# A change to a kernel

A Trainium2 kernel in raw Bass. Each change is traced through the code before it is run; then its result is given, and at the end why.

## The inputs

The reference program's inputs, by name, type and shape:

~~~text
x: float32 [4, 1024, 256]
ctx_2048: float32 [4, 77, 512]
mask_BxS2_ik0: int32 [4, 77]
L0_attn_Wq: float32 [256, 256]
L0_attn_bq: float32 [256]
L0_attn_Wk: float32 [256, 256]
L0_attn_bk: float32 [256]
L0_attn_Wv: float32 [256, 256]
L0_attn_bv: float32 [256]
L0_attn_Wo: float32 [256, 256]
L0_attn_bo: float32 [256]
L0_attn_ln_g: float32 [256]
L0_attn_ln_b: float32 [256]
L0_xattn_b: float32 [1]
L0_ffn_router_w: float32 [256, 8]
L0_ffn_up_w: float32 [8, 256, 1024]
L0_ffn_down_w: float32 [8, 1024, 256]
~~~

## The kernel

This version passes the check below. Parts that the changes do not touch are left out, as marked.

~~~python
import math
from contextlib import ExitStack
import concourse.bass as bass
from concourse import mybir
F32 = mybir.dt.float32
F16 = mybir.dt.float16
BF16 = mybir.dt.bfloat16
I32 = mybir.dt.int32
ALU = mybir.AluOpType
ACT = mybir.ActivationFunctionType
AX_X = mybir.AxisListType.X
SUM = bass.bass_isa.ReduceOp.add
P = 128
B, N, C = 4, 1024, 256
CC = C // P
TB = N // P
NT = B * TB
LH, LD = 16, 16
HPC = P // LD
XH, XD = 8, 32
XPC = P // XD
KEYS = 77
# ... lines 23 to 25 left out
SLOTS = 256
# ... lines 27 to 30 left out
UBANKS = 4
# ... lines 32 to 41 left out
MASKED = -1e30
# ... lines 43 to 53 left out
HT = TB // HALVES
KG = 4
# ... lines 56 to 82 left out
def bank_uses():
    tr, sm, big = {}, {}, {}
    def use(table, *key):
        table[key] = len(table)
# ... lines 87 to 92 left out
    for s in range(STEPS):
        a, after = first_tile(s), first_tile(s + 1)
        c0, c1, c2, c3, c4 = (chain_tile(s, d) for d in range(5))
# ... lines 96 to 101 left out
        if c0 is not None:
            use(tr, "q", c0)
        if a is not None:
            use(big, "qkv", a)
# ... lines 106 to 113 left out
        if c0 is not None:
            use(sm, "out", c0)
# ... lines 116 to 120 left out
        if closing(s) is not None:
            use(sm, "kb", closing(s))
# ... lines 123 to 128 left out
            use(sm, "rt", c4)
        if closing(s) is not None:
            for c in range(CC):
                use(sm, "st", closing(s), c)
        for half in range(HALVES):
            b, i = divmod(s - HALF_STEPS[half], TB + 1)
            if i == 1 and 0 <= b < B:
                use(sm, "pos", b, half)
# ... lines 137 to 142 stand in the diff
    slots = nc.dram_tensor("slot_records", [EXP * CAP, REC], I32, kind="Internal").ap()
    with ExitStack() as all_:
        def keep(name, shape, dt):
            return all_.enter_context(nc.sbuf_tensor(name, shape, dt))
        k = {
            "wu": keep("w_up", [P, EXP, 2, CC, HID], F16),
            "wd": keep("w_down", [P, EXP, 2, HC, C], F16),
            "wpow": keep("w_pow", [P, 2 * EXP], F32),
# ... lines 151 to 161 left out
def attention(nc, k, rows, acc, slots, x, ctx, mask, Wq, bq, Wk, bk, Wv, bv, Wo, bo, ln_g, ln_b, xb, router, up, down):
    st = ExitStack()
    with st:
        def sb(name, shape, dt=F32):
            return st.enter_context(nc.sbuf_tensor(name, shape, dt))
        def ps(name, shape, dt=F32):
            return st.enter_context(nc.psum_tensor(name, shape, dt))
        def sem(name):
            return st.enter_context(nc.semaphore(name))
        ident, ones, nhalf, counted = k["ident"], k["ones"], k["nhalf"], k["counted"]
        QK = sb("QK", [P, TB, 2 * C])
        V = sb("V", [P, TB, CC, P + 1])
# ... lines 174 to 179 left out
        wqkv = sb("wqkv", [P, CC, 3 * C])
        woT = sb("woT", [P, CC, C])
        bias = sb("bias", [P, 3 * C])
        cvec = sb("cvec", [P, C])
        xT = sb("xinT", [P, CC, P])
# ... lines 185 to 190 left out
        bsel = sb("bsel", [P, HPC])
        state = sb("state", [P, CC, P + HPC])
# ... lines 193 to 198 left out
        pr = sb("pr", [P, XH, KEYS])
        pT = sb("pT", [P, FCH, P])
        rw = sb("rw", [P, CC, EXP])
        gb = sb("gb", [P, 2, CC])
        bcol = sb("bcol", [P, 1])
        kmx = sb("kmx", [P, C])
        kdiag = sb("kdiag", [P, CC, P])
        km2 = sb("km2", [P, CC])
# ... lines 207 to 212 stand in the diff
        rstd = sb("rstd", [P, 3, 4])
        xm = sb("xm", [P, 2, XH])
        xmb = sb("xmb", [P, 2, XH])
        xr8 = sb("xr8", [P, 2, XH])
        L = sb("L", [P, TB, EXP])
        lm = sb("lm", [P, TB])
        le = sb("le", [P, TB, EXP])
        cmpa = sb("cmpa", [P, HT, EXP, EXP], BF16)
# ... lines 221 to 225 left out
        before = sb("before", [P, P])
# ... lines 227 to 243 left out
        w_nat = QK[:, :, :].rearrange("p t c -> p (t c)")[:, 0:4 * CC * C].rearrange("p (w o c) -> p w o c", w=4, o=CC)
        slots_init = k["wu"][:, 0].rearrange("p s c h -> p (s c h)").bitcast(I32).rearrange("p (s w) -> p s w", w=REC)
        zeros = k["wu"][:, 1].rearrange("p s c h -> p (s c h)").bitcast(F32)[:, 0:C]
        spare = QK[:, :, :].rearrange("p t c -> p (t c)")
# ... lines 248 to 257 left out
        made, table_step = sem("made"), sem("table_step")
        setup_loaded, setup_loaded2 = sem("setup_loaded"), sem("setup_loaded2")
        consts, zeros_ready, zeros_stored = sem("consts"), sem("zeros_ready"), sem("zeros_stored")
        slots_made, slots_cleared = sem("slots_made"), sem("slots_cleared")
        xa_loaded = [sem(f"xa_loaded{i}") for i in range(2)]
        xres_loaded = [sem(f"xres_loaded{i}") for i in range(2)]
        acc_stored = [sem(f"acc_stored{i}") for i in range(3)]
        rows_stored = [sem(f"rows_stored{i}") for i in range(2)]
        scattered = [sem(f"scattered{h}") for h in range(HALVES)]
        ctx_loaded, mask_loaded, w_loaded, vx_loaded = sem("ctx_loaded"), sem("mask_loaded"), sem("w_loaded"), sem("vx_loaded")
        tr_ready, tr_copied = sem("tr_ready"), sem("tr_copied")
        sm_ready, sm_free = sem("sm_ready"), sem("sm_free")
# ... lines 270 to 277 stand in the diff
        mv_ready = [sem(f"mv_ready{i}") for i in range(3)]
        ve_ready = [sem(f"ve_ready{i}") for i in range(3)]
        rstd_ready = [sem(f"rstd_ready{i}") for i in range(3)]
        z_ready, x1_ready, x2_ready = sem("z_ready"), sem("x1_ready"), sem("x2_ready")
        xm_ready, xmb_ready, p_ready, xr8_ready, r2_ready = (
            sem("xm_ready"), sem("xmb_ready"), sem("p_ready"), sem("xr8_ready"), sem("r2_ready"))
        hi_ready, lo_ready = sem("hi_ready"), sem("lo_ready")
        route_step, le_shift, le_ready, counted_ready = sem("route_step"), sem("le_shift"), sem("le_ready"), sem("counted_ready")
        records_step, records_ready = sem("records_step"), sem("records_ready")
        wsq_ready, wstep, wsc_ready, whi_ready, w_split = (
            sem("wsq_ready"), sem("wstep"), sem("wsc_ready"), sem("whi_ready"), sem("w_split"))
# ... lines 289 to 293 left out
        def tr_bank(key):
            return trans[TR[key] % 2]
        def sm_bank(key):
            return small[SM[key] % 2]
        def big_bank(key):
            return big[BIG[key] % 2]
        def staging(n):
            if n < 2 * EXP - 1:
                return k["wd"][:, EXP - 1].rearrange("p s c h -> p (s c h)").bitcast(F32)
            return V[:, :, :, :].rearrange("p t c m -> p (t c m)")[:, 0:CC * HID]
        block = st.enter_context(nc.Block())
        @block.sync
        def _(sp):
# ... lines 307 to 310 left out
            for w, vec in enumerate((bq, bk, bv)):
                sp.dma_start(bias[:, w * C:(w + 1) * C], vec.partition_broadcast(P)).then_inc(setup_loaded2, 16)
# ... lines 313 to 320 left out
            def load_residual(g):
                if g >= 2:
                    sp.wait_ge(sm_free, SM["wo", g - 2] + 1)
                sp.dma_start(XRES[:, g % 2, :], x_in[g]).then_inc(xres_loaded[g % 2], 16)
            def load_context(b):
                if b >= 1:
                    sp.wait_ge(sm_ready, SM["kt", b - 1, CC - 1] + 1)
# ... lines 328 to 330 left out
            def load_values(b):
                if b == 0:
                    sp.wait_ge(consts, CONST_STEPS)
                else:
                    sp.wait_ge(sm_ready, SM["pv", TB * b - 1] + 1)
                for c, p, h, key, n in SEGMENTS:
                    sp.dma_start(vx[p:p + n, c, h - SPAN[c][0], 0:XD], ctx[b, key:key + n, C + h * XD:C + (h + 1) * XD]).then_inc(vx_loaded, 16)
# ... lines 338 to 347 left out
            def load_piece(n):
# ... lines 349 to 353 left out
                src = (up_in, down_in)[n % 2][n // 2]
                sp.dma_start(staging(n).rearrange("p (c h) -> p c h", c=src.shape[1]), src).then_inc(w_loaded, 16)
# ... lines 356 to 385 left out
        def _(pool):
            n = [0]
            def done(ins):
                n[0] += 1
                ins.then_inc(consts, 1)
# ... lines 391 to 395 left out
            done(pool.memset(V[:, :, :, P:P + 1], 1.0))
# ... lines 397 to 409 left out
            for tile, heads, d in ((hsel, XPC, XD), (bsel, HPC, LD)):
# ... lines 411 to 415 left out
            for c in range(CC):
                done(pool.tensor_copy(state[:, c, P:P + HPC], bsel[:, :]))
# ... lines 418 to 433 left out
            def inverse_deviation(kind, g):
                pool.wait_ge(mv_ready[kind], g + 1)
                at = g % 4
                pool.tensor_scalar(ve[:, kind, at:at + 1], mv[:, kind, at, 1:2], LN_EPS, None, ALU.add).then_inc(ve_ready[kind], 1)
                pool.wait_ge(ve_ready[kind], g + 1)
                pool.tensor_tensor(rstd[:, kind, at:at + 1], ve[:, kind, at:at + 1], nhalf[:, 0:1], ALU.pow).then_inc(rstd_ready[kind], 1)
            def residual_bias(g):
                pool.wait_ge(xres_loaded[g % 2], 16 * (g // 2 + 1))
                if g == 0:
                    pool.wait_ge(sm_free, SM["cv", CC - 1] + 1)
                pool.tensor_tensor(XRES[:, g % 2, :], XRES[:, g % 2, :], cvec[:, :], ALU.add).then_inc(xc_ready, 1)
            def second_residual(g):
                pool.wait_ge(x1_ready, g + 1)
                pool.wait_ge(sm_free, SM["pv", g] + 1)
                pool.tensor_tensor(X2[:, g % 3, :], X2[:, g % 3, :], X1[:, g % 3, :], ALU.add).then_inc(r2_ready, 1)
            def mask_row(b):
                pool.wait_ge(mask_loaded, 16 * (b + 1))
                pool.tensor_scalar(mrow[:, :], mint[:, :], -1.0, 1.0, ALU.mult, ALU.add).then_inc(mask_step, 1)
                pool.wait_ge(mask_step, b + 1)
                if b >= 1:
                    pool.wait_ge(big_ready, BIG["lg", TB * b - 1] + 1)
                for h in range(XPC):
                    ins = pool.tensor_scalar(mbf[:, h, :], mrow[:, :], MASKED, None, ALU.mult)
                ins.then_inc(mask_ready, 1)
# ... lines 458 to 462 left out
            for s in range(STEPS):
                c0, c1, c3, c4 = (chain_tile(s, d) for d in (0, 1, 3, 4))
# ... lines 465 to 467 left out
                if c0 is not None:
                    inverse_deviation(0, c0)
# ... lines 470 to 499 left out
        def _(act):
            for w in range(4):
                for o in range(CC):
                    act.wait_ge(tr_ready, TR["w", w, o] + 1)
                    dst = wqkv[:, :, w * C + o * P:w * C + (o + 1) * P] if w < 3 else woT[:, :, o * P:(o + 1) * P]
                    act.activation(dst, tr_bank(("w", w, o))[:, 0:CC, :], ACT.Copy).then_inc(tr_copied, 1)
            def copy_turned(dst, kind, g, scale=1.0):
                act.wait_ge(tr_ready, TR[kind, g] + 1)
                act.activation(dst[:, :, :], tr_bank((kind, g))[:, 0:CC, :], ACT.Copy, scale=scale).then_inc(tr_copied, 1)
            def copy_probs(kind, g):
                rows_, at, n = (P, 0, 4) if kind == "pa" else (FLAT - 4 * P, 4, 1)
                act.wait_ge(tr_ready, TR[kind, g] + 1)
                if g >= 1:
                    act.wait_ge(sm_ready, SM["pv", g - 1] + 1)
                act.activation(pT[0:rows_, at:at + n, :], tr_bank((kind, g))[0:rows_, 0:n, :], ACT.Copy).then_inc(tr_copied, 1)
# ... lines 515 to 520 left out
            def split_high(n):
                act.wait_ge(wsc_ready, n + 1)
                act.activation(high_place(n), staging(n), ACT.Copy, scale=wsc[:, 0:1]).then_inc(whi_ready, 1)
            def shares(b, half):
                act.wait_ge(le_shift, HALVES * b + half + 1)
                at = slice(HT * half, HT * (half + 1))
                act.activation(le[:, at, :], le[:, at, :], ACT.Exp).then_inc(le_ready, 1)
            copy_turned(xT, "x", 0)
            for s in range(STEPS):
                a, after = first_tile(s), first_tile(s + 1)
                c0, c1, c2, c3, c4 = (chain_tile(s, d) for d in range(5))
                if c1 is not None:
# ... lines 533 to 538 stand in the diff
                    copy_turned(xT, "x", after)
                for half in range(HALVES):
                    b, i = divmod(s - HALF_STEPS[half] - 1, TB + 1)
                    if i == 0 and 0 <= b < B:
                        shares(b, half)
                if a is not None:
                    act.wait_ge(qs_ready, a + 1)
                    act.activation(QK[:, a % TB, 0:C], QK[:, a % TB, 0:C], ACT.Exp).then_inc(qe_ready, 1)
                n, odd = divmod(s - FIRST_PIECE, 2)
                if odd == 1 and 0 <= n < 2 * EXP:
                    split_high(n)
                if c3 is not None:
                    copy_probs("pa", c3)
                    copy_probs("pb", c3)
# ... lines 553 to 562 stand in the diff
                    act.wait_ge(x2_ready, c4 + 1)
                    if c4 >= 2:
                        act.wait_ge(rows_stored[c4 % 2], 16 * (c4 // 2))
                    act.activation(XR[:, c4 % 2, 0:C], X2[:, c4 % 3, :], ACT.Copy, scale=XSCALE).then_inc(hi_ready, 1)
                    copy_turned(x2T, "x2", c4)
                if c2 is not None:
                    act.wait_ge(big_free, BIG["lg", c2] + 1)
                    act.activation(pr[:, :, :], pr[:, :, :], ACT.Exp).then_inc(p_ready, 1)
# ... lines 571 to 573 left out
        def _(dve):
            def small_wait(key):
                dve.wait_ge(sm_ready, SM[key] + 1)
                return sm_bank(key)
            dve.wait_ge(setup_loaded2, 16 * 8)
            dve.wait_ge(consts, ONES_MADE)
            for c in range(CC):
                dve.tensor_scalar(kdiag[:, c, :], ones[:, :], gb[:, 1, c:c + 1], None, ALU.mult).then_inc(lnbb_ready, 1)
            for c in range(CC):
                cv = small_wait(("cv", c))
                dve.tensor_tensor(cvec[:, c * P:(c + 1) * P], cv[:, 0:P], cvec[:, c * P:(c + 1) * P], ALU.add).then_inc(sm_free, 1)
            for c in range(CC):
                dve.tensor_scalar(woT[:, c, :], woT[:, c, :], gb[:, 0, c:c + 1], None, ALU.mult).then_inc(woT_ready, 1)
            def scale(n):
                at = k["wpow"][:, n:n + 1]
                norm2 = small_wait(("nm", n))
                dve.tensor_scalar(wcl[:, :], norm2[:, 0:1], 1e-30, None, ALU.max).then_inc(sm_free, 1)
                dve.wait_ge(sm_free, SM["nm", n] + 1)
                dve.tensor_scalar(wcl[:, :].bitcast(I32), wcl[:, :].bitcast(I32), 1, EXPONENT, ALU.logical_shift_right, ALU.bitwise_and).then_inc(wstep, 1)
                dve.wait_ge(wstep, 3 * n + 1)
                dve.tensor_scalar(at, wcl[:, :], ROOT_BIAS, None, ALU.mult).then_inc(wstep, 1)
# ... lines 595 to 597 left out
                dve.tensor_scalar(wsc[:, :], wrp[:, :], WTARGET, None, ALU.mult).then_inc(wsc_ready, 1)
            def split_low(n):
# ... lines 600 to 602 left out
                dve.scalar_tensor_tensor(out=at[:, 1, :], in0=staging(n), scalar=wsc[:, 0:1], in1=at[:, 0, :],
                                         op0=ALU.mult, op1=ALU.subtract).then_inc(w_split, 1)
            def sums(kind, g, src):
                dve.bn_stats(stat[:, kind, g % 2, :], src).then_inc(stat_ready[kind], 1)
            def moments(kind, g):
                dve.wait_ge(stat_ready[kind], g + 1)
                dve.bn_aggr(mv[:, kind, g % 4, :], stat[:, kind, g % 2, :]).then_inc(mv_ready[kind], 1)
            def norm(kind, g, tile, ready):
                dve.wait_ge(rstd_ready[kind], g + 1)
                dve.tensor_scalar(tile, tile, mv[:, kind, g % 4, 0:1], rstd[:, kind, g % 4:g % 4 + 1], ALU.subtract, ALU.mult).then_inc(ready, 1)
            def key_blocks(b):
                for c in range(CC):
                    kt = small_wait(("kt", b, c))
                    dve.tensor_tensor(kbd[:, c, :, :], kt[:, 0:KEYS].unsqueeze(1).to_broadcast([P, XPC, KEYS]),
                                      hsel[:, :].unsqueeze(2).to_broadcast([P, XPC, KEYS]), ALU.mult).then_inc(sm_free, 1)
            def take_qkv(g):
# ... lines 619 to 630 stand in the diff
                    dve.wait_ge(kmx_ready, g)
                    dve.tensor_tensor(kmx[:, :], kmx[:, :], QK[:, i, C:2 * C], ALU.max).then_inc(kmx_ready, 1)
                dve.wait_ge(qm_ready, g + 1)
                dve.tensor_tensor(q3, q3, qm[:, g % 2, :].unsqueeze(2).to_broadcast([P, LH, LD]), ALU.subtract).then_inc(qs_ready, 1)
            def key_maximum(b):
                km = small_wait(("km", b))
                dve.tensor_reduce(km2[:, :], km[:, 0:C].rearrange("p (c t) -> p c t", c=CC), AX_X, ALU.max).then_inc(sm_free, 1)
                dve.wait_ge(sm_free, SM["km", b] + 1)
                for c in range(CC):
# ... lines 640 to 658 stand in the diff
                Lh, lmh = L[:, at, :], lm[:, at]
                lj = Lh.unsqueeze(2).to_broadcast([P, HT, EXP, EXP])
                le_ = Lh.unsqueeze(3).to_broadcast([P, HT, EXP, EXP])
                r0 = ROUTE_STEPS * (HALVES * b + half)
                dve.tensor_reduce(lmh, Lh, AX_X, ALU.max).then_inc(route_step, 1)
                dve.tensor_tensor(cmpa[:, :, :, :], lj, le_, ALU.is_gt).then_inc(route_step, 1)
                dve.tensor_tensor(cmpb[:, :, :, :], lj, le_, ALU.is_equal).then_inc(route_step, 1)
                dve.wait_ge(route_step, r0 + 1)
                dve.tensor_tensor(le[:, at, :], Lh, lmh.unsqueeze(2).to_broadcast([P, HT, EXP]), ALU.subtract).then_inc(le_shift, 1)
                dve.wait_ge(route_step, r0 + 3)
                dve.tensor_tensor(cmpb[:, :, :, :], cmpb[:, :, :, :], lower[:, :, :].unsqueeze(1).to_broadcast([P, HT, EXP, EXP]), ALU.mult).then_inc(route_step, 1)
                dve.wait_ge(route_step, r0 + 4)
                dve.tensor_tensor(cmpa[:, :, :, :], cmpa[:, :, :, :], cmpb[:, :, :, :], ALU.add).then_inc(route_step, 1)
                dve.wait_ge(route_step, r0 + 5)
                dve.tensor_reduce(rk[:, at, :], cmpa[:, :, :, :], AX_X, ALU.add).then_inc(route_step, 1)
                dve.wait_ge(route_step, r0 + 6)
                dve.tensor_scalar(counted[:, :, 1:HT + 1].rearrange("p e t -> p t e"), rk[:, at, :], float(TOPK), None, ALU.is_lt).then_inc(route_step, 1)
                dve.tensor_tensor(eqs[:, :, :, :], rk[:, at, :].unsqueeze(2).to_broadcast([P, HT, TOPK, EXP]),
                                  jc[:, :, :].unsqueeze(1).to_broadcast([P, HT, TOPK, EXP]), ALU.is_equal).then_inc(route_step, 1)
                dve.wait_ge(route_step, r0 + 7)
                dve.tensor_tensor_scan(cum[:, :, :].rearrange("p e t -> p (e t)"), reset[:, :, :].rearrange("p e t -> p (e t)"),
                                       counted[:, :, :].rearrange("p e t -> p (e t)"), 0.0, ALU.mult, ALU.add).then_inc(route_step, 1)
                dve.wait_ge(route_step, r0 + 9)
                dve.tensor_copy(counted[:, :, 0], cum[:, :, HT]).then_inc(counted_ready, 1)
            def gates(b, half):
# ... lines 684 to 686 left out
                dve.scalar_tensor_tensor(out=le[:, at, :], in0=rk[:, at, :], scalar=float(TOPK), in1=le[:, at, :],
                                         op0=ALU.is_lt, op1=ALU.mult).then_inc(route_step, 1)
                dve.wait_ge(route_step, r0 + 10)
                dve.tensor_reduce(gsum[:, 0, at], le[:, at, :], AX_X, ALU.add).then_inc(route_step, 1)
                pos = small_wait(("pos", b, half))[:, 0:EXP * HT].rearrange("p (e t) -> p e t", e=EXP)
                dve.tensor_tensor(posx[:, :, :], pos, ebase[:, :].unsqueeze(2).to_broadcast([P, EXP, HT]), ALU.add).then_inc(sm_free, 1)
                dve.wait_ge(route_step, r0 + 11)
                dve.reciprocal(gsum[:, 1, at], gsum[:, 0, at]).then_inc(route_step, 1)
                dve.wait_ge(sm_free, SM["pos", b, half] + 1)
                dve.tensor_tensor(prods[:, :, :, :], eqs[:, :, :, :], posx[:, :, :].rearrange("p e t -> p t e").unsqueeze(2).to_broadcast([P, HT, TOPK, EXP]),
                                  ALU.mult).then_inc(route_step, 1)
                dve.wait_ge(route_step, r0 + 12)
                dve.tensor_tensor(le[:, at, :], le[:, at, :], gsum[:, 1, at].unsqueeze(2).to_broadcast([P, HT, EXP]), ALU.mult).then_inc(route_step, 1)
                dve.wait_ge(route_step, r0 + 13)
                dve.tensor_reduce(posf[:, :, :], prods[:, :, :, :], AX_X, ALU.add).then_inc(route_step, 1)
# ... lines 702 to 704 left out
                dve.tensor_tensor(prods[:, :, :, :], eqs[:, :, :, :], le[:, at, :].unsqueeze(2).to_broadcast([P, HT, TOPK, EXP]), ALU.mult).then_inc(route_step, 1)
                dve.tensor_copy(posi[:, half, :], posf[:, :, :].rearrange("p t j -> p (t j)")).then_inc(records_step, 1)
                dve.tensor_scalar(recs[:, half, :, :, 0], tokbase[:, :].unsqueeze(2).to_broadcast([P, HT, TOPK]), float(b * N + half * HT * P), None,
                                  ALU.add).then_inc(records_step, 1)
                dve.wait_ge(route_step, r0 + 16)
                dve.wait_ge(records_step, 2 * (HALVES * b + half + 1))
                dve.tensor_reduce(recs[:, half, :, :, 1].bitcast(F32), prods[:, :, :, :], AX_X, ALU.add).then_inc(records_ready, 1)
            def tile_tables():
                n = [0]
                def done(ins):
                    n[0] += 1
                    ins.then_inc(table_step, 1)
# ... lines 717 to 719 left out
                dve.tensor_scalar(steps[:, :], iof[:, 0:PER], float(SLOTS), None, ALU.mult).then_inc(table_step, 1)
# ... lines 721 to 723 left out
                dve.tensor_scalar(fac[:, 0, :], wp[:, :, 0], 1.0 / (XSCALE * WTARGET), None, ALU.mult).then_inc(table_step, 1)
                dve.scalar_tensor_tensor(out=fac[:, 2, :], in0=wp[:, :, 0], scalar=1.0 / (HTARGET * WTARGET),
                                         in1=wp[:, :, 1], op0=ALU.mult, op1=ALU.mult).then_inc(table_step, 1)
                dve.wait_ge(table_step, 2)
                dve.tensor_scalar(fac[:, 1, :], iv[:, :, 0], HTARGET, None, ALU.mult).then_inc(table_step, 1)
                n[0] = 5
                counts = small_wait(("cnt",))
                done(dve.tensor_tensor(cmpt[:, :, :], counts[:, 0:EXP].unsqueeze(2).to_broadcast([P, EXP, PER]),
                                       steps[:, :].unsqueeze(1).to_broadcast([P, EXP, PER]), ALU.is_gt))
                done(dve.tensor_reduce(tiles[:, :], cmpt[:, :, :], AX_X, ALU.add))
                done(dve.tensor_tensor_scan(endt[:, :], ones[:, 0:EXP], tiles[:, :], 0.0, ALU.mult, ALU.add))
                done(dve.tensor_tensor(past[:, :, 1:EXP], iof[:, 0:ETILES].unsqueeze(2).to_broadcast([P, ETILES, EXP - 1]),
                                       endt[:, 0:EXP - 1].unsqueeze(1).to_broadcast([P, ETILES, EXP - 1]), ALU.is_ge))
                done(dve.tensor_reduce(te[:, :], past[:, :, 1:EXP + 1], AX_X, ALU.add))
                done(dve.tensor_tensor(hot[:, :, :], past[:, :, 0:EXP], past[:, :, 1:EXP + 1], ALU.subtract))
                done(dve.tensor_tensor(start[:, :], endt[:, :], tiles[:, :], ALU.subtract))
                done(dve.scalar_tensor_tensor(out=first[:, :], in0=start[:, :], scalar=-float(SLOTS), in1=expert_slot[:, :], op0=ALU.mult, op1=ALU.add))
                done(dve.tensor_tensor(parts[:, :, :], hot[:, :, :], first[:, :].unsqueeze(1).to_broadcast([P, ETILES, EXP]), ALU.mult))
                done(dve.tensor_reduce(slot_sum[:, :], parts[:, :, :], AX_X, ALU.add))
                done(dve.scalar_tensor_tensor(out=k["tile_slot"][:, :], in0=iof[:, :], scalar=float(SLOTS), in1=slot_sum[:, :], op0=ALU.mult, op1=ALU.add))
                done(dve.tensor_copy(k["tile_expert"][:, :], te[:, :]))
                for f, dst in enumerate((k["up_scale"], k["h_scale"], k["y_scale"])):
                    done(dve.tensor_tensor(parts[:, :, :], hot[:, :, :], fac[:, f, :].unsqueeze(1).to_broadcast([P, ETILES, EXP]), ALU.mult))
                    done(dve.tensor_reduce(dst[:, :], parts[:, :, :], AX_X, ALU.add))
            for s in range(STEPS):
                a = first_tile(s)
                c0, c1, c2, c3, c4 = (chain_tile(s, d) for d in range(5))
                n, odd = divmod(s - FIRST_PIECE, 2)
                piece = n if odd == 1 and 0 <= n < 2 * EXP else None
                close = closing(s)
# ... lines 754 to 758 left out
                if close is not None:
                    key_maximum(close)
# ... lines 761 to 766 left out
                if c0 is not None:
                    o = small_wait(("out", c0))[:, 0:CC * (P + HPC)].rearrange("p (c m) -> p c m", c=CC)
                    rd = rden[:, c0 % 2, :].rearrange("p (c h) -> p c h", c=CC)
                    dve.reciprocal(rd, o[:, :, P:P + HPC]).then_inc(rden_ready, 1)
                if c0 is not None:
                    dve.wait_ge(rden_ready, c0 + 1)
                    dve.tensor_tensor(Z[:, :].rearrange("p (c h d) -> p c h d", c=CC, h=HPC),
                                      o[:, :, 0:P].rearrange("p c (h d) -> p c h d", h=HPC),
                                      rd.unsqueeze(3).to_broadcast([P, CC, HPC, LD]), ALU.mult).then_inc(sm_free, 1)
                if c1 is not None:
# ... lines 777 to 780 left out
                    dve.tensor_tensor(X1[:, c1 % 3, :], y[:, 0:C], XRES[:, c1 % 2, :], ALU.add).then_inc(sm_free, 1)
                if c0 is not None:
                    dve.wait_ge(sm_free, SM["out", c0] + 1)
                    sums(0, c0, Z[:, :])
                if c1 is not None:
                    dve.wait_ge(sm_free, SM["wo", c1] + 1)
                    sums(1, c1, X1[:, c1 % 3, :])
                if c0 is not None:
                    moments(0, c0)
                if c1 is not None:
                    moments(1, c1)
                if close is not None:
                    shift_keys(close)
                if c4 is not None:
                    norm(2, c4, X2[:, c4 % 3, :], x2_ready)
                if c2 is not None:
                    lg = big_bank(("lg", c2))[:, LOGIT0:LOGIT0 + XH * KEYS].rearrange("p (h k) -> p h k", h=XH)
                    dve.wait_ge(big_ready, BIG["lg", c2] + 1)
                    dve.tensor_reduce(xm[:, c2 % 2, :], lg, AX_X, ALU.max).then_inc(xm_ready, 1)
                if c0 is not None:
                    norm(0, c0, Z[:, :], z_ready)
                if c2 is not None:
                    dve.wait_ge(xm_ready, c2 + 1)
                    dve.tensor_scalar(xmb[:, c2 % 2, :], xm[:, c2 % 2, :], bcol[:, 0:1], None, ALU.add).then_inc(xmb_ready, 1)
                if c1 is not None:
                    norm(1, c1, X1[:, c1 % 3, :], x1_ready)
                if c2 is not None:
# ... lines 808 to 810 left out
                    dve.scalar_tensor_tensor(out=pr[:, :, :], in0=lg, scalar=bcol[:, 0:1],
                                             in1=xmb[:, c2 % 2, :].unsqueeze(2).to_broadcast([P, XH, KEYS]),
                                             op0=ALU.add, op1=ALU.subtract).then_inc(big_free, 1)
                if c3 is not None:
                    o = small_wait(("pv", c3))[:, 0:XH * (XD + 1)].rearrange("p (h m) -> p h m", h=XH)
                    dve.reciprocal(xr8[:, c3 % 2, :].unsqueeze(2), o[:, :, XD:XD + 1]).then_inc(xr8_ready, 1)
                if c4 is not None:
                    dve.wait_ge(hi_ready, c4 + 1)
                    dve.wait_ge(x2_ready, c4 + 1)
                    dve.scalar_tensor_tensor(out=XR[:, c4 % 2, C:2 * C], in0=X2[:, c4 % 3, :], scalar=XSCALE, in1=XR[:, c4 % 2, 0:C],
                                             op0=ALU.mult, op1=ALU.subtract).then_inc(lo_ready, 1)
                if c3 is not None:
# ... lines 823 to 825 left out
                    dve.tensor_tensor(X2[:, c3 % 3, :].rearrange("p (h d) -> p h d", h=XH), o[:, :, 0:XD],
                                      xr8[:, c3 % 2, :].unsqueeze(2).to_broadcast([P, XH, XD]), ALU.mult).then_inc(sm_free, 1)
                if c4 is not None:
                    lg8 = small_wait(("rt", c4))
                    dve.tensor_copy(L[:, c4 % TB, :], lg8[:, 0:EXP]).then_inc(sm_free, 1)
                if close is not None:
                    build_state(close)
# ... lines 833 to 851 left out
        def _(pe):
            def turn_into(key):
                pe.wait_ge(tr_copied, TR[key] - 1)
                return tr_bank(key)
            def turn(kind, g, src):
                dst = turn_into((kind, g))
                for c in range(CC):
                    ins = pe.transpose(dst[:, c, :], src[:, c * P:(c + 1) * P], ident[:, :])
                ins.then_inc(tr_ready, 1)
            def small_into(key):
                pe.wait_ge(sm_free, SM[key] - 1)
                return sm_bank(key)
# ... lines 864 to 869 stand in the diff
            for w in range(4):
                for o in range(CC):
                    use = TR["w", w, o]
                    if use >= 2:
                        pe.wait_ge(tr_copied, use - 1)
                    for c in range(CC):
                        ins = pe.transpose(trans[use % 2][:, c, :], w_nat[:, w, o, c * P:(c + 1) * P], ident[:, :])
                    ins.then_inc(tr_ready, 1)
# ... lines 878 to 881 left out
            for half in range(CC):
                for c in range(CC):
                    ins = pe.matmul(sm_bank(("cv", half))[:, 0:P], kdiag[:, c, :], woT[:, c, half * P:(half + 1) * P],
                                    start=(c == 0), stop=(c == CC - 1))
                ins.then_inc(sm_ready, 1)
            for s in range(STEPS):
                a, after = first_tile(s), first_tile(s + 1)
                c0, c1, c2, c3, c4 = (chain_tile(s, d) for d in range(5))
                close = closing(s)
                b, i = divmod(s - TB - 2, TB + 1)
                if i == 0 and 0 <= b < B:
                    pe.wait_ge(ctx_loaded, 16 * (b + 1))
                    for c in range(CC):
                        pe.transpose(small_into(("kt", b, c))[:, 0:KEYS], ctx_sb[:, c * P:(c + 1) * P], ident[0:KEYS, 0:KEYS]).then_inc(sm_ready, 1)
                if c1 is not None:
                    pe.wait_ge(z_ready, c1 + 1)
                    turn("z", c1, Z[:, :])
                if c0 is not None:
                    pe.wait_ge(qe_ready, c0 + 1)
                    turn("q", c0, QK[:, c0 % TB, 0:C])
                if a is not None:
                    pe.wait_ge(tr_copied, TR["x", a] + 1)
                    dst = big_into(("qkv", a))
                    for c in range(CC):
                        pe.matmul(dst[:, 0:2 * C], xT[:, c, :], wqkv[:, c, 0:2 * C], start=(c == 0), stop=(c == CC - 1))
                    for c in range(CC):
                        ins = pe.matmul(dst[:, 2 * C:3 * C], xT[:, c, :], wqkv[:, c, 2 * C:3 * C], start=(c == 0), stop=(c == CC - 1))
                    ins.then_inc(big_ready, 1)
                if close is not None:
                    pe.wait_ge(kmx_ready, TB * (close + 1))
                    dst = small_into(("km", close))
                    for c in range(CC):
                        ins = pe.transpose(dst[:, c * P:(c + 1) * P], kmx[:, c * P:(c + 1) * P], ident[:, :])
                    ins.then_inc(sm_ready, 1)
                n, odd = divmod(s - FIRST_PIECE, 2)
                if odd == 1 and 0 <= n < 2 * EXP:
                    pe.wait_ge(wsq_ready, n + 1)
                    pe.matmul(small_into(("nm", n))[:, 0:1], ones[:, :], wsq[:, 0:1], start=True, stop=True).then_inc(sm_ready, 1)
                if c2 is not None:
                    pe.wait_ge(x1_ready, c2 + 1)
                    turn("x1", c2, X1[:, c2 % 3, :])
                if after is not None:
                    pe.wait_ge(xa_loaded[after % 2], 16 * (after // 2 + 1))
                    turn("x", after, XA[:, after % 2, :])
# ... lines 926 to 932 stand in the diff
                    ins.then_inc(sm_ready, 1)
                if c1 is not None:
                    pe.wait_ge(tr_copied, TR["z", c1] + 1)
                    if c1 == 0:
                        pe.wait_ge(woT_ready, CC)
                    dst = small_into(("wo", c1))
                    for c in range(CC):
                        ins = pe.matmul(dst[:, 0:C], zT[:, c, :], woT[:, c, :], start=(c == 0), stop=(c == CC - 1))
                    ins.then_inc(sm_ready, 1)
                if c3 is not None:
                    pe.wait_ge(p_ready, c3 + 1)
                    flat = pr[:, :, :].rearrange("p h k -> p (h k)")
                    for kind, chunks in (("pa", range(4)), ("pb", range(4, FCH))):
                        dst = turn_into((kind, c3))
                        for c in chunks:
                            n = min(P, FLAT - c * P)
                            ins = pe.transpose(dst[0:n, c % 4, :], flat[:, c * P:c * P + n], ident[:, :])
                        ins.then_inc(tr_ready, 1)
                if close is not None:
                    pe.wait_ge(kdiag_ready, CC * (close + 1))
                    pe.matmul(small_into(("kb", close))[:, 0:C], ones[:, :], kdiag[:, :, :].rearrange("p c t -> p (c t)"),
                              start=True, stop=True).then_inc(sm_ready, 1)
                if c2 is not None:
                    pe.wait_ge(tr_copied, TR["x1", c2] + 1)
                    if c2 % TB == 0:
                        pe.wait_ge(sm_free, SM["kt", c2 // TB, CC - 1] + 1)
                        pe.wait_ge(mask_ready, c2 // TB + 1)
                    logits = big_into(("lg", c2))
                    for c in range(CC):
                        dst = logits[:, LOGIT0 + c * XPC * KEYS:LOGIT0 + (c + 1) * XPC * KEYS]
                        pe.matmul(dst, x1T[:, c, :], kbd[:, c, :, :].rearrange("p h k -> p (h k)"), start=True, stop=False)
                        ins = pe.matmul(dst, one16[:, :], mbf[:, :, :].rearrange("p h k -> p (h k)"), start=False, stop=True)
                    ins.then_inc(big_ready, 1)
                if c3 is not None:
# ... lines 967 to 969 left out
                    dst = small_into(("pv", c3))
                    for c, (h0, h1) in enumerate(SPAN):
                        n = min(P, FLAT - c * P)
                        ins = pe.matmul(dst[:, h0 * (XD + 1):h1 * (XD + 1)], pT[0:n, c, :],
                                        vx[0:n, c, 0:h1 - h0, :].rearrange("p h d -> p (h d)"),
                                        start=(c == 0), stop=(c == FCH - 1), skip_group_check=True)
                    ins.then_inc(sm_ready, 1)
                if c4 is not None:
                    pe.wait_ge(x2_ready, c4 + 1)
                    turn("x2", c4, X2[:, c4 % 3, :])
                    pe.wait_ge(tr_copied, TR["x2", c4] + 1)
                    dst = small_into(("rt", c4))
                    for c in range(CC):
# ... lines 983 to 989 stand in the diff
                        dst = small_into(("st", close, c))
                        for i in range(TB):
                            if c == 0 and i % (TB // KG) == 0:
                                pe.wait_ge(ke_ready, KG * close + i * KG // TB + 1)
                            ins = pe.matmul(dst[:, 0:P + 1], QK[:, i, C + c * P:C + (c + 1) * P], V[:, i, c, :], start=(i == 0), stop=(i == TB - 1))
                        ins.then_inc(sm_ready, 1)
                for half in range(HALVES):
                    b, i = divmod(s - HALF_STEPS[half], TB + 1)
                    if i == 1 and 0 <= b < B:
                        pe.wait_ge(counted_ready, HALVES * b + half + 1)
                        dst = small_into(("pos", b, half))[:, 0:EXP * HT]
                        pe.matmul(dst, before[:, :], counted[:, :, 1:HT + 1], start=True, stop=False)
                        pe.matmul(dst, ones[:, :], cum[:, :, 0:HT], start=False, stop=True).then_inc(sm_ready, 1)
            pe.matmul(small_into(("cnt",))[:, 0:EXP], ones[:, :], counted[:, :, 0], start=True, stop=True).then_inc(sm_ready, 1)
def experts(nc, k, rows, acc, slots):
    st = ExitStack()
    with st:
        def sb(name, shape, dt=F32):
            return st.enter_context(nc.sbuf_tensor(name, shape, dt))
        def ps(name, shape, dt=F32):
            return st.enter_context(nc.psum_tensor(name, shape, dt))
        def sem(name):
            return st.enter_context(nc.semaphore(name))
        rec = sb("rec", [P, RING, SB, REC], I32)
        xg = sb("xg", [P, 2, SB, ROW // 2])
        xT = sb("xT", [P, 2, 2 * CC, SLOTS], F16)
# ... lines 1016 to 1024 left out
        rec_loaded = [sem(f"rec_loaded{i}") for i in range(RING)]
        xg_loaded = [sem(f"xg_loaded{i}") for i in range(2)]
        y_added = [sem(f"y_added{i}") for i in range(2)]
        xt_ready, xt_copied, up_ready, gelu_ready = sem("xt_ready"), sem("xt_copied"), sem("up_ready"), sem("gelu_ready")
        hh_ready, hl_ready, down_ready, y_ready = sem("hh_ready"), sem("hl_ready"), sem("down_ready"), sem("y_ready")
        gate_ready, table_loaded = sem("gate_ready"), sem("warm_ready")
        block = st.enter_context(nc.Block())
# ... lines 1032 to 1045 left out
        def _(pool):
# ... lines 1047 to 1054 left out
            def result(t):
# ... lines 1056 to 1058 left out
                for j in range(SB):
                    pool.indirect_dma_start(acc, bass.IndirectOffsetOnAxis(ap=rec[:, t % RING, j, 0:1], axis=0),
                                            y[:, t % 2, j, :], None, compute_op=ALU.add).then_inc(y_added[t % 2], 16)
# ... lines 1062 to 1072 left out
        def _(pe):
            def row_transposes(t):
# ... lines 1075 to 1077 left out
                for q in range(2 * CC):
                    for j in range(SB):
                        ins = pe.transpose(xtile(t)[:, q, j * P:(j + 1) * P], xg[:, t % 2, j, q * P // 2:(q + 1) * P // 2].bitcast(F16), k["ident16"][:, :])
                ins.then_inc(xt_ready, 1)
            def expert_of(t):
                return pe.value_load(k["tile_expert"][0:1, t:t + 1], min_val=0, max_val=EXP - 1)
            def up_products(t):
# ... lines 1085 to 1087 left out
                for g in range(NG):
# ... lines 1089 to 1091 left out
                    for i in range(GRP):
                        m = (GRP * g + i) * P
                        n = 0
                        for c in range(CC):
                            for ws, xs in ((0, 0), (0, 1), (1, 0)):
                                ins = pe.matmul(psu[use % UBANKS][:, i * SLOTS:(i + 1) * SLOTS], w[:, ws, c, m:m + P], xT[:, t % 2, xs * CC + c, :],
                                                start=(n == 0), stop=(n == 3 * CC - 1))
                                n += 1
                    ins.then_inc(up_ready, 1)
            def down_products(t):
# ... lines 1102 to 1104 left out
                for j in range(SB):
# ... lines 1106 to 1108 left out
                    for c in range(HC):
                        for hs, ws in ((0, 0), (0, 1), (1, 0)):
                            ins = pe.matmul(ytile(t)[:, j, :], (hh, hl)[hs][:, t % 2, c, j * P:(j + 1) * P], w[:, ws, c, :],
                                            start=(n == 0), stop=(n == 3 * HC - 1))
                            n += 1
                    ins.then_inc(down_ready, 1)
# ... lines 1115 to 1124 left out
        def _(act):
# ... lines 1126 to 1133 left out
            def results(t):
# ... lines 1135 to 1138 left out
                for j in range(SB):
                    act.activation(y[:, t % 2, j, :], ytile(t)[:, j, :], ACT.Copy, scale=gate[:, t % 2, j:j + 1]).then_inc(y_ready, 1)
# ... lines 1141 to 1146 left out
        def _(dve):
            def take_rows(t):
# ... lines 1149 to 1151 left out
                dve.tensor_copy(xT[:, t % 2, :, :], xtile(t)).then_inc(xt_copied, 1)
# ... lines 1153 to 1155 left out
                dve.tensor_scalar(gate[:, t % 2, :], rec[:, t % RING, :, 1].bitcast(F32), k["y_scale"][:, t:t + 1], None, ALU.mult).then_inc(gate_ready, 1)
            def halves(t):
                if t >= 2:
                    dve.wait_ge(down_ready, SB * (t - 1))
                for g in range(NG):
# ... lines 1161 to 1164 left out
                    dve.tensor_scalar(hi, h[:, use % UBANKS, :], k["h_scale"][:, t:t + 1], None, ALU.mult).then_inc(hh_ready, 1)
# ... lines 1166 to 1174 left out
def last_norm(nc, k, acc, out):
    st = ExitStack()
    with st:
        def sem(name):
            return st.enter_context(nc.semaphore(name))
# ... lines 1180 to 1263 left out
~~~

## The check

Each version is built for the chip and then run in the instruction-level simulator with its race detector on. The run must end, and the outputs must be finite and agree with the reference within bounds. A version can fail by a data race, a semaphore race, a deadlock, NaN or inf, wrong values, a read of memory that it has not written, or a refusal by the build. The simulator fills memory that was never written with NaN and refuses most reads of bytes that still belong to an earlier tile.

## Change 1, to the kernel above

~~~diff
--- before.py
+++ after.py
@@ -137,6 +137,7 @@
     use(sm, "cnt")
     return tr, sm, big
 TR, SM, BIG = bank_uses()
+BIG_ORDER = list(BIG)
 def layer_kernel(nc, x, ctx, mask, Wq, bq, Wk, bk, Wv, bv, Wo, bo, ln_g, ln_b, xb, router, up, down, out):
     rows = nc.dram_tensor("token_rows", [ROWS, ROW // 2], F32, kind="Internal").ap()
     acc = nc.dram_tensor("token_sums", [ROWS, C], F32, kind="Internal").ap()
@@ -207,6 +208,7 @@
         qm = sb("qm", [P, 2, LH])
         rden = sb("rden", [P, 2, LH])
         rst = sb("rst", [P, CC])
+        sums_v = kdiag
         stat = sb("stat", [P, 3, 2, 6])
         mv = sb("mv", [P, 3, 4, 2])
         ve = sb("ve", [P, 3, 4])
@@ -270,8 +272,9 @@
         big_ready, big_free = sem("big_ready"), sem("big_free")
         lnbb_ready, woT_ready = sem("lnbb_ready"), sem("woT_ready")
         mask_step, mask_ready = sem("mask_step"), sem("mask_ready")
-        qk_ready, qm_ready, qs_ready, qe_ready, kmx_ready = (
-            sem("qk_ready"), sem("qm_ready"), sem("qs_ready"), sem("qe_ready"), sem("kmx_ready"))
+        kv_ready, qm_ready, qs_ready, qe_ready, kmx_ready = (
+            sem("kv_ready"), sem("qm_ready"), sem("qs_ready"), sem("qe_ready"), sem("kmx_ready"))
+        kdown_ready, state_ready = sem("kdown_ready"), sem("state_ready")
         kdiag_ready, ks_ready, ke_ready, rst_ready = sem("kdiag_ready"), sem("ks_ready"), sem("ke_ready"), sem("rst_ready")
         rden_ready, xc_ready = sem("rden_ready"), sem("xc_ready")
         stat_ready = [sem(f"stat_ready{i}") for i in range(3)]
@@ -533,6 +536,13 @@
                     copy_turned(zT, "z", c1)
                 if c0 is not None:
                     copy_turned(qT, "q", c0)
+                if a is not None:
+                    act.wait_ge(big_ready, BIG["qkv", a] + 1)
+                    if a >= TB:
+                        act.wait_ge(sm_ready, SM["st", a // TB - 1, CC - 1] + 1)
+                    src = big_bank(("qkv", a))
+                    act.activation(QK[:, a % TB, C:2 * C], src[:, C:2 * C], ACT.Copy).then_inc(kv_ready, 1)
+                    act.activation(V[:, a % TB, :, 0:P], src[:, 2 * C:3 * C].rearrange("p (c d) -> p c d", c=CC), ACT.Copy).then_inc(kv_ready, 1)
                 if c2 is not None:
                     copy_turned(x1T, "x1", c2, XD ** -0.5)
                 if after is not None:
@@ -553,10 +563,7 @@
                 b = closing(s)
                 if b is not None:
                     for q in range(KG):
-                        if q < KG - 1:
-                            act.wait_ge(ks_ready, (KG - 1) * b + q + 1)
-                        else:
-                            act.wait_ge(sm_free, SM["kb", b] + 1)
+                        act.wait_ge(ks_ready, KG * b + q + 1)
                         at = slice(q * TB // KG, (q + 1) * TB // KG)
                         act.activation(QK[:, at, C:2 * C], QK[:, at, C:2 * C], ACT.Exp).then_inc(ke_ready, 1)
                 if c4 is not None:
@@ -619,12 +626,11 @@
                 i = g % TB
                 src = big_bank(("qkv", g))
                 dve.wait_ge(big_ready, BIG["qkv", g] + 1)
-                dve.tensor_tensor(QK[:, i, :], src[:, 0:2 * C], bias[:, 0:2 * C], ALU.add).then_inc(qk_ready, 1)
-                dve.tensor_tensor(V[:, i, :, 0:P], src[:, 2 * C:3 * C].rearrange("p (c d) -> p c d", c=CC),
-                                  bias[:, 2 * C:3 * C].rearrange("p (c d) -> p c d", c=CC), ALU.add).then_inc(big_free, 1)
+                dve.tensor_tensor(QK[:, i, 0:C], src[:, 0:C], bias[:, 0:C], ALU.add).then_inc(big_free, 1)
                 q3 = QK[:, i, 0:C].rearrange("p (h d) -> p h d", h=LH)
-                dve.wait_ge(qk_ready, g + 1)
+                dve.wait_ge(big_free, BIG["qkv", g] + 1)
                 dve.tensor_reduce(qm[:, g % 2, :], q3, AX_X, ALU.max).then_inc(qm_ready, 1)
+                dve.wait_ge(kv_ready, 2 * g + 1)
                 if i == 0:
                     dve.tensor_copy(kmx[:, :], QK[:, i, C:2 * C]).then_inc(kmx_ready, 1)
                 else:
@@ -640,19 +646,26 @@
                     dve.tensor_scalar(kdiag[:, c, :], ident[:, :], km2[:, c:c + 1], None, ALU.mult).then_inc(kdiag_ready, 1)
             def shift_keys(b):
                 kb = small_wait(("kb", b))
+                bk_ = bias[:, C:2 * C]
+                dve.tensor_tensor(kmx[:, :], kb[:, 0:C], bk_, ALU.add).then_inc(sm_free, 1)
+                dve.wait_ge(sm_free, SM["kb", b] + 1)
+                dve.tensor_tensor(kmx[:, :], kmx[:, :], bk_, ALU.subtract).then_inc(kdown_ready, 1)
+                dve.wait_ge(kdown_ready, b + 1)
                 for q in range(KG):
                     at = slice(q * TB // KG, (q + 1) * TB // KG)
-                    dve.tensor_tensor(QK[:, at, C:2 * C], QK[:, at, C:2 * C], kb[:, 0:C].unsqueeze(1).to_broadcast([P, TB // KG, C]), ALU.subtract
-                                      ).then_inc(ks_ready if q < KG - 1 else sm_free, 1)
+                    dve.tensor_tensor(QK[:, at, C:2 * C], QK[:, at, C:2 * C], kmx[:, :].unsqueeze(1).to_broadcast([P, TB // KG, C]), ALU.subtract
+                                      ).then_inc(ks_ready, 1)
             def build_state(b):
                 for c in range(CC):
                     sp_ = small_wait(("st", b, c))
                     dve.reciprocal(rst[:, c:c + 1], sp_[:, P:P + 1]).then_inc(rst_ready, 1)
                     dve.wait_ge(rst_ready, CC * b + c + 1)
-                    dve.scalar_tensor_tensor(out=state[:, c, 0:P].rearrange("p (h d) -> p h d", h=HPC),
-                                             in0=sp_[:, 0:P].rearrange("p (h d) -> p h d", h=HPC), scalar=rst[:, c:c + 1],
-                                             in1=bsel[:, :].unsqueeze(2).to_broadcast([P, HPC, LD]),
-                                             op0=ALU.mult, op1=ALU.mult).then_inc(sm_free, 1)
+                    dve.scalar_tensor_tensor(out=sums_v[:, c, :], in0=sp_[:, 0:P], scalar=rst[:, c:c + 1],
+                                             in1=bias[:, 2 * C + c * P:2 * C + (c + 1) * P], op0=ALU.mult, op1=ALU.add).then_inc(sm_free, 1)
+                for c in range(CC):
+                    dve.wait_ge(sm_free, SM["st", b, c] + 1)
+                    dve.tensor_tensor(state[:, c, 0:P].rearrange("p (h d) -> p h d", h=HPC), sums_v[:, c, :].rearrange("p (h d) -> p h d", h=HPC),
+                                      bsel[:, :].unsqueeze(2).to_broadcast([P, HPC, LD]), ALU.mult).then_inc(state_ready, 1)
             def choose(b, half):
                 at = slice(HT * half, HT * (half + 1))
                 dve.wait_ge(sm_free, SM["rt", TB * b + HT * (half + 1) - 1] + 1)
@@ -864,6 +877,9 @@
             def big_into(key):
                 if BIG[key] >= 2:
                     pe.wait_ge(big_free, BIG[key] - 1)
+                    kind, g = BIG_ORDER[BIG[key] - 2]
+                    if kind == "qkv":
+                        pe.wait_ge(kv_ready, 2 * (g + 1))
                 return big_bank(key)
             pe.wait_ge(consts, IDENT_MADE)
             pe.wait_ge(setup_loaded, 16 * 4)
@@ -926,7 +942,7 @@
                 if c0 is not None:
                     pe.wait_ge(tr_copied, TR["q", c0] + 1)
                     if c0 % TB == 0:
-                        pe.wait_ge(sm_free, SM["st", c0 // TB, CC - 1] + 1)
+                        pe.wait_ge(state_ready, CC * (c0 // TB + 1))
                     dst = small_into(("out", c0))
                     for c in range(CC):
                         ins = pe.matmul(dst[:, c * (P + HPC):(c + 1) * (P + HPC)], qT[:, c, :], state[:, c, :], start=True, stop=True)
@@ -983,7 +999,7 @@
                         ins = pe.matmul(dst[:, 0:EXP], x2T[:, c, :], rw[:, c, :], start=(c == 0), stop=(c == CC - 1))
                     ins.then_inc(sm_ready, 1)
                 if close is not None:
-                    pe.wait_ge(big_free, BIG["qkv", TB * (close + 1) - 1] + 1)
+                    pe.wait_ge(kv_ready, 2 * TB * (close + 1))
                     if close == 0:
                         pe.wait_ge(consts, CONST_STEPS)
                     for c in range(CC):
~~~

### Trace

1. Hunks in order.
- `BIG_ORDER = list(BIG)`: big-bank keys by use number.
- `sums_v = kdiag`: second name for the [P, CC, P] SBUF buffer.
- Semaphores: `qk_ready` goes; `kv_ready`, `kdown_ready`, `state_ready` come.
- ScalarE: two new copies per tile, from the qkv PSUM tile to QK columns C:2C and to V.
- ScalarE closing loop: waits `KG * b + q + 1` on `ks_ready` for all quarters.
- `take_qkv`: VectorE takes only q (0:C) with bias, frees the big bank, then waits `kv_ready`.
- `shift_keys`: kb goes through `kmx`, with bk added and subtracted; `build_state`: bv added, two passes.
- PE `big_into`: extra `kv_ready` wait; `out` waits `state_ready`; `st` waits `kv_ready`.

2. Algebra. Does dropping bk and bv from the tiles change the result? The k exponentials are normalised over tokens by the ones column (`sp_[:, P:P + 1]`), so a per-feature bk cancels. For v, sum(ke·(v+bv))/sum(ke) = sum(ke·v)/sum(ke) + bv, and `in1=bias[:, 2 * C + c * P:...]` with `op0=ALU.mult, op1=ALU.add` gives that along v's columns. The later multiply by `bsel` masks off-head blocks. In `shift_keys`, (kb + bk) − bk differs from kb by rounding only. Values hold.

3. `kv_ready` counts. Tile g adds 2: k first, then v, both on ScalarE, which is strict FIFO. VectorE waits 2g+1: 1 for g=0, 17 for g=8, 63 for g=31; that means k of g has landed. PE before `st` waits 2·8·(close+1): 16, 32, 48, 64, which is both copies of all eight tiles. One engine increments, so no other increment can meet the wait.

4. Reuse of big tiles. `big_into` waits `big_free >= BIG[key] - 1`, and where the use two back was a qkv, `kv_ready >= 2*(g+1)`. While only qkv uses exist, use 2 is g=2: `BIG_ORDER[0]` is qkv 0, wait 2. Where the use two back is lg, VectorE's `big_free` alone covers it in these lines. The PE overwrite of a still-read tile is closed by these two waits.

5. Overwriting QK k and V in a new batch. For a=8, ScalarE waits `SM["st", 0, CC - 1] + 1`, so PE has read batch 0's k and V in full; the shift and exponentials precede those matmuls through `ks_ready` and `ke_ready`. At the start, QK holds `w_nat`; ScalarE itself waited each `TR["w", w, o] + 1`, so its reads by PE are done. Uses of `spare` are left out and cannot be judged. V column P is not touched by `0:P`.

6. q columns. VectorE overwrites QK[:, 0, 0:C] for tile 8 after `big_ready`. From the printed offsets c0=0 appears to fall in that step, and PE issues `turn("q", c0, ...)` before the qkv matmul; the Trainium skill's TensorEngine page says matmuls start and complete in program order, so the `big_ready` count carries it.

7. `kdiag` under its second name. `key_maximum` writes it, PE's kb matmul reads it, and `shift_keys` begins with `small_wait(("kb", b))`. `build_state` comes later on the same engine, so its write follows that read. Each pass-two read waits `SM["st", b, c] + 1`. The next `key_maximum` is later in VectorE order, behind VectorE's waits on the `out` results, whose matmuls waited for `state_ready`.

8. `kmx`. PE's km transposes read it; `key_maximum` waited for `SM["km", b]` before `shift_keys` writes it. Its add is waited through `sm_free`, its subtract through `kdown_ready >= b + 1`, before the four quarter subtracts. The next batch's `tensor_copy` follows on VectorE, behind its wait for the `st` results, whose matmuls waited for `ke_ready`, which ScalarE raises only after its `ks_ready` waits.

9. Self waits on `sm_free`. kb is preceded in PE order by km, nm, out and wo, whose VectorE frees stand before `shift_keys` where printed; `scale`'s call is in omitted lines, as is `key_blocks`'. For st, pv and rt come first and are freed above `build_state`. Both st frees are issued before pass two waits, so no VectorE wait there stands ahead of its own increment.

10. New ScalarE wait in step order. ScalarE stops at `BIG["qkv", a] + 1` before the x1T and next xT copies. PE issues qkv before `turn("x1", c2, ...)` and before turning the next x, and needs xT of a, copied in the previous step. It also needs z and q turns, whose inputs come from earlier steps. No cycle shows.

11. State. `out` waits `state_ready >= CC * (b + 1)`: 2 for batch 0, 8 for batch 3. Two writes per batch, so the count is met by both. Overwriting batch b's state follows VectorE's own waits on the `out` results.

12. PSUM banks of the qkv tile. Who reads which bank, and when? The tile is 768 fp32. The matmul `dst[:, 0:2 * C]` writes 512 fp32 = 2048 bytes at once; one matmul must stay in one bank, so q (bytes 0 to 1023) and k (1024 to 2047) fill one bank exactly. v is in the next.
VectorE: `dve.wait_ge(big_ready, BIG["qkv", g] + 1)`, then reads `src[:, 0:C]`.
ScalarE: `act.wait_ge(big_ready, BIG["qkv", a] + 1)`, then reads `src[:, C:2 * C]`.
Both are released by the same increment. Is there another order? ScalarE's only further wait is on the previous batch's `st`; it does not wait `big_free`. VectorE waits `kv_ready` only after its PSUM read has been issued. For g=0 neither waits on the other; the same for g=12 and g=31.
Both read all 128 partitions, hence the same bank and the same quadrants, at disjoint columns. The Trainium skill's PSUM page states that two different engines on one bank and quadrant at once raise a collision, VectorE read against ScalarE read included and disjoint columns included, with wrong data to the readers. The removed code had VectorE read q, k and v alone.

13. Can the two reads be kept apart by chance? ScalarE may be late with copies of z and q, and VectorE with other work, so overlap depends on timing in later steps; in the first tiles both engines have little else printed before the wait. No semaphore orders them on any schedule.

14. Weighing. Arithmetic, counts, buffer aliasing and the slot waits hold in the printed lines. The one fault found is the unordered pair of reads, VectorE on q and ScalarE on k, in one PSUM bank, repeated for 32 tiles. It touches no shared bytes, so a detector that looks only at overlapping bytes, or only at writes, would let it by; one that applies the bank rule would stop at the first tile. The forecast is a PSUM bank conflict, with real doubt on whether read against read is reported.

Verdict before the run: it fails with a data race (chance of passing: 42 in 100).

### Result

The version failed with a data race.

~~~text
PsumBankConflict: PSUM bank conflict (core 0): Activation READ(big0) and the earlier DVE READ(big0) both use PSUM bank 4, partitions 0-31, and nothing orders them: the earlier instruction is DVE instruction #7 and engine Activation is only synchronized with DVE instructions through #2.
Prior Instruction I-2597 : DVE TensorTensor wait:S[big_ready]>=1 out=[dt.float32@QK_set:[[4096, 128], [1, 256]]] in=[dt.float32@big0_set:[[1024, 128], [1, 256]], dt.float32@bias_set:[[768, 128], [1, 256]]] op=AluOpType.add  update:S[big_free]++1
Current Instruction I-1623 : ACT Activation wait:S[big_ready]>=1 out=[dt.float32@QK_set+256:[[4096, 128], [1, 256]]] in=[dt.float32@big0_set+256:[[1024, 128], [1, 256]], 0, 1, 0] func=ActivationFunctionType.Copy  update:S[kv_ready]++1
Prior Instruction Traceback:
  File 
~~~

## Trying a fix

Step 12: in PSUM bank 4, Activation's k copy (I-1623, big0_set+256) conflicts with VectorE's q add (I-2597, DVE #7); ScalarE is ordered only through #2. The repair makes ScalarE wait for `big_free`, which that add raises; this also keeps its QK and V writes behind VectorE's earlier work.

~~~diff
--- before.py
+++ after.py
@@ -539,4 +539,5 @@
                 if a is not None:
                     act.wait_ge(big_ready, BIG["qkv", a] + 1)
+                    act.wait_ge(big_free, BIG["qkv", a] + 1)
                     if a >= TB:
                         act.wait_ge(sm_ready, SM["st", a // TB - 1, CC - 1] + 1)
~~~

The q add raises `big_free` to `BIG["qkv", a] + 1` when it completes, so both ScalarE reads follow it for every tile, and `kv_ready` still guards the PE overwrite. The new wait holds back the x1T and xT copies and `shares`. It could close a cycle only if VectorE needed one of those, or other ScalarE work behind the wait, before its q add in `take_qkv`; the printed order suggests not, but the call is left out. A hidden fault in omitted uses of QK is the other risk. Chance of passing: 86 in 100.

The patched version passed the check.

The run confirms that one wait removes the conflict and that no deadlock or further fault shows; the patched version was not run on a chip. It cures the fault: ScalarE's k read now follows VectorE's q read. It gives up the overlap of those two reads, and v, in another bank, waits too. VectorE could instead wait for `kv_ready` before its q add; that order was not run, and it would not by itself keep ScalarE's QK and V writes behind VectorE's earlier work, part of which is left out. The deadlock forecast leaned on the left-out `take_qkv` call, as it admits.

## Why change 1 failed

The deciding rule comes from the Trainium skill's PSUM page and goes by bank and quadrant, not by bytes, with read against read included. Before the change VectorE alone read the qkv tile, q and k in one instruction, so no second engine read that bank. A chip would be harmed whenever the two reads overlap: the page measured `PSUM_COLLISION` and wrong data for this pairing, disjoint columns included.

The trace in hindsight. The forecast was right, and step 12 decided it. The doubt left in step 14, whether read against read is reported, is settled: it is.

Step 12 also holds in that VectorE waits for `kv_ready` only after its PSUM read. In the other direction, ScalarE waits for a VectorE count of the same tile, `qs_ready`, only after its own copies. The patched version adds such a count, `big_free`, in front of them.

Recounted and correct: `kv_ready` 1, 17, 63 and 16, 32, 48, 64; `state_ready` 2 and 8. Steps 5 and 9 left omitted lines open; step 6 rested on an apparent step offset.

To carry over. When a change splits the evacuation of one PSUM tile between VectorE and ScalarE, work out which 2 KiB bank and which 32-partition quadrants each slice falls in; accesses by two engines to one bank and quadrant that nothing orders can collide, at disjoint columns and even when both are reads.
